# A change to a kernel

A Trainium2 kernel in raw Bass. Each change is traced through the code before it is run; then its result is given, and at the end why.

## The kernel

This version passes the check below. Parts that the changes do not touch are left out, as marked.

~~~python
from contextlib import ExitStack
import concourse.bass as bass
from concourse import mybir
F32 = mybir.dt.float32
F32R = mybir.dt.float32r
I32 = mybir.dt.int32
ALU = mybir.AluOpType
ACT = mybir.ActivationFunctionType
AX = mybir.AxisListType
P = 128
B, L = 2, 1024
H, C = 512, 4
D = H * C
NF = D // P
HC = H // P
NH, HD = 16, 32
# ... lines 17 to 20 left out
T = 512
NB = B * L // T
TT = T // P
KT = L // P
NA = (C - 1) * RH
ROWS = 128
HALF = ROWS // 2
WALL = H + ROWS
# ... lines 29 to 32 left out
class Count:
    def __init__(self, ctx, nc, name, per=1, unit=1, credit=0):
        self.sem = ctx.enter_context(nc.semaphore(name))
        self.per, self.unit, self.credit = per, unit, credit
    def at(self, i=0, k=1):
        assert not isinstance(k, int) or k * self.unit + self.credit > 0, "a wait's value stays positive"
        return i * (self.per * self.unit) + (k * self.unit + self.credit)
class Chain:
    def __init__(self, count):
        self.count, self.sem, self.step = count, count.sem, 0
# ... lines 43 to 52 left out
def setup_phase(nc, io, t):
    with ExitStack() as ctx:
        def ev(name, **k):
            return Count(ctx, nc, "s0_" + name, **k)
# ... lines 57 to 59 left out
        ang = ctx.enter_context(nc.sbuf_tensor("ang", [P, 2, B * KT, HD // 2], F32))
        turns = ctx.enter_context(nc.sbuf_tensor("turns", [P, 2, B * KT, HD // 2], F32))
# ... lines 62 to 65 left out
        loaded = ev("loaded", unit=16)
# ... lines 67 to 71 left out
        with nc.Block() as block:
# ... lines 73 to 77 left out
            def _(eng):
                for dst, src in loads:
                    eng.dma_start(dst, src).then_inc(loaded.sem, loaded.unit)
                eng.wait_ge(loaded.sem, loaded.at(k=len(loads)))
            @block.vector
            def _(eng):
# ... lines 84 to 90 left out
                eng.wait_ge(loaded.sem, loaded.at(k=len(loads)))
                eng.tensor_copy(pos_f[:], pos_i[:]).then_inc(dve_order.sem, 1)
                eng.wait_ge(dve_order.sem, dve_order.next(0))
                pb = pos_f[:].unsqueeze(2).to_broadcast([P, B * KT, HD // 2])
                ib = inv[:].unsqueeze(1).to_broadcast([P, B * KT, HD // 2])
# ... lines 96 to 140 left out
            def _(eng):
# ... lines 142 to 147 left out
                eng.wait_ge(loaded.sem, loaded.at(k=len(loads)))
# ... lines 149 to 158 left out
def read_phase(nc, io, t):
    with ExitStack() as ctx:
        def ev(name, **k):
            return Count(ctx, nc, "s1_" + name, **k)
# ... lines 163 to 169 stand in the diff
        ZH = [sb("ZH", [P, HC, T], F32R), nc.alloc_sbuf_tensor_at("ZH_last", [P, HC, T], F32R, offset=t["x_at"])]
        ZL = [sb("ZL", [P, HC, T], F32R), nc.alloc_sbuf_tensor_at("ZL_last", [P, HC, T], F32R, offset=t["x_at"] + 4 * HC * T)]
        R = sb("R", [P, 4, T])
        RT = sb("RT", [P, H])
        OUT = sb("OUT", [P, TT, H])
# ... lines 175 to 179 left out
        w_in, w_high, w_low = ev("w_in", per=4, unit=16), ev("w_high", per=3), ev("w_low", per=3)
        RAW = [SQY[:]] + [nc.alloc_sbuf_tensor_at(f"w_raw{o}", [P, HC, T], F32, offset=z_at + (o - 1) * 4 * HC * T)[:] for o in (1, 2)]
        def weights(k, o):
            return t[k][:, o * HC * H:(o + 1) * HC * H].rearrange("p (a n) -> p a n", a=HC)
        def z_place(n, s):
            return 1 if (n, s) == (NB - 1, 1) else 0
        xn_out = [ev(f"xn_out{a}", per=C, unit=16) for a in range(2)]
        xm, xv = ev("xm", per=2), ev("xv", per=HC + 1)
# ... lines 188 to 192 left out
        ys, z, zl = ev("ys", per=3), ev("z_and_high", per=6), ev("zl", per=3)
        X_COPIED, X_SQUARED, X_RSTD = (1, HC + 2), 2, HC + 3
        X_SCALED = HC
# ... lines 196 to 202 stand in the diff
        with nc.Block() as block:
            @block.gpsimd
            def _(eng):
                eng.wait_ge(w_in.sem, w_in.at(0, 4))
                for c in range(C):
                    eng.dma_start(*rows_of_x(t, io["x_c"], c, 1)).then_inc(x_in[1].sem, x_in[1].unit)
                for n in range(2, NB):
# ... lines 210 to 215 left out
            def _(eng):
                def store(n, s, tt):
                    if s:
                        eng.wait_ge(qk_ready.sem, qk_ready.at(n, (s - 1) * TT + tt + 1))
                    else:
                        eng.wait_ge(pjv_used.sem, pjv_used.at(n, tt + 1))
                    b, h = n // (L // T), n % (L // T)
                    eng.dma_start(io["qkv_s"][:, OUTPUT[s], b * (NH // 2):(b + 1) * (NH // 2), h * TT + tt:h * TT + tt + 1, :],
                                  OUT[:, tt].rearrange("p (h a d) -> p h a d", h=NH // 2, a=1)).then_inc(stored[tt].sem, stored[tt].unit)
                eng.wait_ge(x_in[0].sem, x_in[0].at(0, C))
                eng.dma_start(t["read1"][:], io["read1"]).then_inc(w_in.sem, w_in.unit)
                for o in range(3):
                    eng.dma_start(RAW[o], io["qkv"][:, o * HC * H:(o + 1) * HC * H].rearrange("p (a n) -> p a n", a=HC)).then_inc(w_in.sem, w_in.unit)
                for n in range(NB + 1):
                    for tt in range(TT if n else 0):
                        store(n - 1, 0, tt)
                    if n < NB:
                        eng.wait_ge(xn.sem, xn.at(n, X_SCALED + HC))
# ... lines 234 to 246 stand in the diff
                    for j in range(4):
                        mm = eng.matmul(ps[j * (P // 4):(j + 1) * (P // 4), bank], weights(j), tiles[:, j], start=start, stop=stop,
                                        skip_group_check=True)
# ... lines 250 to 252 left out
                def x_mean(n):
                    eng.wait_ge(x_in[n % 2].sem, x_in[n % 2].at(n // 2, C))
                    past(eng, x_act, n - 1, X_RSTD)
# ... lines 256 to 261 left out
                def x_var(n, g):
# ... lines 263 to 265 left out
                    quarters(XS, lambda j: t["ones_p"][:], SQX[g % 2], g == 0, g == HC - 1).then_inc(xv.sem, xv.unit)
                def x_var_close(n):
                    eng.wait_ge(x_act.sem, x_act.at(n, X_COPIED[1]))
                    close(XS, 0, xv)
                def read(n, s):
                    for hc in range(HC):
                        eng.wait_ge(xn.sem, xn.at(n, X_SCALED + hc + 1))
                        past(eng, y_in, n, s * HC + hc - 1)
                        if n + s + hc == 0:
                            eng.wait_ge(w_in.sem, w_in.at(0, 4))
                        quarters(RD[hc % 2], lambda j: t["read1"][:, 4 * hc + j, OUTPUT[s]], X[:, n % 2, 4 * hc:4 * hc + 4], True, True
                                 ).then_inc(rd.sem, rd.unit)
                def y_mean(n, s):
                    eng.wait_ge(y_in.sem, y_in.at(n, (s + 1) * HC))
                    past(eng, yc, n, s)
# ... lines 281 to 284 left out
                def y_var(n, s):
                    eng.wait_ge(y_act.sem, y_act.at(n, 3 * s + Y_SQUARED))
                    past(eng, y_act, n, 3 * s)
# ... lines 288 to 291 left out
                def project(n, s, first=0, last=TT):
# ... lines 293 to 298 left out
                    for tt in range(first, last):
                        k = s * TT + tt
                        bank = PJ[(n * 3 * TT + k) % NP]
                        before = (n * 3 * TT + k - NP) % (3 * TT)
                        m = n if k >= NP else n - 1
                        if before < TT:
                            past(eng, pjv_used, m, before + 1)
                        else:
                            past(eng, pjq_used, m, before - TT + 1)
                        step = 0
                        for ic in range(HC):
                            for zz, ww in ((ZH, "qkv_h"), (ZL, "qkv_h"), (ZH, "qkv_l")):
                                mm = eng.matmul(ps[:, bank], zz[place][:, ic, tt * P:(tt + 1) * P], t[ww][:, bass.ts(o * HC + ic, H)],
# ... lines 312 to 342 left out
                for n in range(1, NB + 1):
                    now, new = n < NB, n + 1 < NB
# ... lines 345 to 385 left out
            def _(eng):
# ... lines 387 to 393 left out
                def high(o):
                    eng.wait_ge(w_in.sem, w_in.at(0, 4))
                    eng.activation(weights("qkv_h", o), RAW[o], ACT.Copy).then_inc(w_high.sem, w_high.unit)
                def x_copy(n, k):
                    if k == 1:
                        eng.wait_ge(xm.sem, xm.at(n, 1))
                    else:
                        eng.wait_ge(xv.sem, xv.at(n, HC))
                    eng.activation(R[:, 0], ps[:, XS], ACT.Copy).then_inc(x_act.sem, x_act.unit)
                def x_square(n, g):
                    eng.wait_ge(xn.sem, xn.at(n, g + 1))
                    if g >= 2:
                        eng.wait_ge(xv.sem, xv.at(n, g - 1))
                    eng.activation(SQX[g % 2][:], X[:, n % 2, 4 * g:4 * g + 4], ACT.Square).then_inc(x_act.sem, x_act.unit)
                def x_rstd(n):
                    eng.wait_ge(xv.sem, xv.at(n, HC + 1))
# ... lines 410 to 436 left out
                def z_high(n, s):
# ... lines 438 to 440 left out
                    if z_place(n, s):
                        eng.wait_ge(xn_out[0].sem, xn_out[0].at(NB // 2 - 1, C))
                        eng.wait_ge(rd.sem, rd.at(NB - 2, 3 * HC))
# ... lines 444 to 446 left out
                def v_out(n, tt):
                    eng.wait_ge(pj.sem, pj.at(n, tt + 1))
                    past(eng, stored[tt], n - 1, 3)
                    eng.activation(OUT[:, tt], ps[:, PJ[(n * 3 * TT + tt) % NP]], ACT.Copy).then_inc(pjv_used.sem, pjv_used.unit)
# ... lines 451 to 541 left out
            def _(eng):
                def low(o):
# ... lines 544 to 566 left out
                def rope(n, s, tt):
                    k = s * TT + tt
                    eng.wait_ge(pj.sem, pj.at(n, k + 1))
                    src = ps[:, PJ[(n * 3 * TT + k) % NP]].rearrange("p (h d) -> p h d", h=NH)
                    tile = slice(n * TT + tt, n * TT + tt + 1)
                    cos = t["cos"][:, tile, :].to_broadcast([P, NH, HD])
                    sin = t["sin"][:, tile, :].to_broadcast([P, NH, HD])
                    a = OUT[:, tt].rearrange("p (h d) -> p h d", h=NH)
                    b = RT[:].rearrange("p (h d) -> p h d", h=NH)
                    hf = HD // 2
                    past(eng, qk_ready, n, k - TT)
                    eng.wait_ge(stored[tt].sem, stored[tt].at(n, s))
                    eng.tensor_tensor(a, src, cos, ALU.mult)
                    eng.tensor_tensor(b[:, :, 0:hf], src[:, :, hf:HD], sin[:, :, 0:hf], ALU.mult)
                    eng.tensor_tensor(b[:, :, hf:HD], src[:, :, 0:hf], sin[:, :, hf:HD], ALU.mult).then_inc(pjq_used.sem, pjq_used.unit)
                    eng.wait_ge(pjq_used.sem, pjq_used.at(n, k - TT + 1))
                    eng.tensor_tensor(OUT[:, tt], OUT[:, tt], RT[:], ALU.add).then_inc(qk_ready.sem, qk_ready.unit)
# ... lines 584 to 587 left out
                for o in range(3):
                    low(o)
# ... lines 590 to 599 left out
                for n in range(1, NB + 1):
                    now, new = n < NB, n + 1 < NB
# ... lines 602 to 626 left out
                    for tt in range(TT):
                        rope(n - 1, 2, tt)
# ... lines 629 to 631 left out
def attention_phase(nc, io, t):
    with ExitStack() as ctx:
        def ev(name, **k):
            return Count(ctx, nc, "s2_" + name, **k)
# ... lines 636 to 642 stand in the diff
        VO = [sb(f"v_ones{a}", [P, KT, 2, 2 * HD]) for a in range(2)]
        zeros = sb("zeros", [P, KT, 2, HD])
        MAXES = sb("maxes", [P, 2, KT, 2])
        NM = sb("neg_max", [P, 2, KT], F32R)
        NPT = 3
        PT = [sb(f"probs{a}", [P, 2, T]) for a in range(NPT)]
        RC = sb("recip", [P, 2, T])
        OT = [sb(f"heads_out{a}", [P, L]) for a in range(2)]
        ones = sb("ones_row", [STACK + 1, L])
        HF = NF // 2
        SIGN = [sb(f"sign_raw{a}", [P, HF, P]) for a in range(2)]
        SIGN_H, SIGN_L = ([sb(f"sign_{k}{a}", [P, HF, P], F32R) for a in range(2)] for k in ("high", "low"))
        APART, ONE, OTHER = sb("apart", [P, 2 * PAIRS]), sb("one", [P, 1]), sb("other", [P, 4])
        SIZE = sb("sign_low_size", [P, HF * P])
        WIDE = (2 * HC * P, WALL)
        WRAW = [sb(f"weight_raw{a}", [P, WIDE[a]]) for a in range(2)]
        WSPLIT = [sb(f"weight_split{a}", [P, 2, WIDE[a]], F32R) for a in range(2)]
        araw_at = (nc.sbuf_base + 31) // 32 * 32
        ARAW, ASPLIT = sb("wall_raw", [P, HC, WALL]), sb("wall_split", [P, HC, 2, WALL], F32R)
        ps = ctx.enter_context(nc.psum_tensor("ps2", [P, 8, 512], F32))
        TURN, MX, SC, O = (0, 1), (2, 3), 4, (6, 7)
        YH, YL = (nc.alloc_sbuf_tensor_at(f"y_first_{n}", [P, HC, T], F32R, offset=st_at + (6 * k + 2) * 4 * L) for k, n in enumerate(("high", "low")))
        YIN = ARAW[:, :, 0:T]
        ERAW = nc.alloc_sbuf_tensor_at("expand_raw", [ROWS, NX, P], F32, offset=araw_at)
# ... lines 667 to 669 left out
        MXP = [(e, q, a, min((q + 1) * P - a, T)) for e in range(2) for q in range(KT) for a in range(0, (q + 1) * P, T)]
        SCP = [(h, k, max(k * P, h * T), (h + 1) * T - max(k * P, h * T))
               for h in range(L // T) for k in range((h + 1) * TT)]
        NMX, NSC = len(MXP), len(SCP)
        HMX = NMX // 2
        last_of = [max(p for p, x in enumerate(SCP) if x[0] == h) + 1 for h in range(L // T)]
        loaded = [ev(f"loaded_{n}", unit=16) for n in "qkv"]
        high, low, v_in = ev("high", per=4), ev("low", per=2), ev("v_in")
# ... lines 678 to 684 left out
        stored = [ev(f"stored{a}", per=2, unit=16) for a in range(2)]
# ... lines 686 to 696 left out
        def past(eng, count, i, k=1):
            if i * count.per + k > 0:
                eng.wait_ge(count.sem, count.at(i, k) if k > 0 else count.at(0, i * count.per + k))
# ... lines 700 to 702 left out
        def front(n):
            return 0 <= n < PAIRS
        with nc.Block() as block:
            @block.sync
            def _(eng):
                def load(o, n):
                    eng.dma_start(G[o][:], io["qkv_s"][:, o, n:n + 1]).then_inc(loaded[o].sem, loaded[o].unit)
# ... lines 710 to 722 left out
                def store_heads(n):
                    eng.wait_ge(o_out.sem, o_out.at(n, 4))
                    for e in range(2):
                        eng.dma_start(io["y_s"][n * 2 + e:n * 2 + e + 1].rearrange("a d t -> (a d) t"), OT[n % 2][64 * e:64 * e + HD]
                                      ).then_inc(stored[n % 2].sem, stored[n % 2].unit)
                def load_operands(n):
                    eng.wait_ge(high.sem, high.at(n - 1, 4))
# ... lines 730 to 737 stand in the diff
                load_operands(1)
                eng.wait_ge(ones_in.sem, ones_in.at(k=2))
                for a in range(3):
# ... lines 741 to 744 left out
                for n in range(PAIRS + 1):
                    if front(n + 1):
                        eng.wait_ge(v_in.sem, v_in.at(n))
                        load(2, n + 1)
                    if n >= 2:
                        store_heads(n - 2)
                    if n == PAIRS - 4:
                        for a in range(2):
                            eng.wait_ge(stored[a].sem, stored[a].at(PAIRS // 4 - 1, 2))
                        eng.wait_ge(wall_expand_y_cut.sem, wall_expand_y_cut.at(k=4))
                        eng.dma_start(YIN, io["y_v"][:, 0:HC, 0:T]).then_inc(const_y_in.sem, const_y_in.unit)
                    if front(n):
# ... lines 757 to 762 stand in the diff
                        store_weights(1, n)
                        if n == 1:
                            eng.wait_ge(wall_expand_y_cut.sem, wall_expand_y_cut.at(k=2))
# ... lines 766 to 769 left out
                store_heads(PAIRS - 1)
                eng.wait_ge(wall_out.sem, wall_out.at())
                eng.wait_ge(const_y_in.sem, const_y_in.at(k=len(consts) + 2))
                for a in range(2):
                    eng.wait_ge(stored[a].sem, stored[a].at(PAIRS // 2 - 1, 2))
                    eng.wait_ge(sign_out[a].sem, sign_out[a].at(PAIRS - 1, 2))
                    eng.wait_ge(weight_out[a].sem, weight_out[a].at(PAIRS - 1))
            @block.gpsimd
            def _(eng):
                for a in range(2):
                    eng.memset(VO[a][:], 1.0)
                eng.memset(zeros[:], 0.0)
                eng.memset(MAXES[:], -3e38)
# ... lines 783 to 789 stand in the diff
                    eng.wait_ge(sign_in[e].sem, sign_in[e].at(n))
                    past(eng, sign_out[e], n - 1, 2)
                    eng.tensor_tensor(SIGN_H[e][:], SIGN[e][:], ONE[:].unsqueeze(2).to_broadcast([P, HF, P]), ALU.mult).then_inc(probed.sem, probed.unit)
                    eng.wait_ge(probed.sem, probed.at(n, 2 * e + 1))
                    past(eng, judged, n - 1, e + 1)
                    eng.tensor_tensor(SIGN_L[e][:], SIGN[e][:], SIGN_H[e][:].bitcast(F32), ALU.subtract).then_inc(probed.sem, probed.unit)
                def cut_weights(n, e):
                    eng.wait_ge(weight_in[e].sem, weight_in[e].at(n))
                    past(eng, weight_out[e], n - 1)
# ... lines 799 to 801 left out
                for n in range(PAIRS):
                    take_v(n)
                    if n == 2:
                        eng.wait_ge(const_y_in.sem, const_y_in.at(k=len(consts) + 1))
                        eng.tensor_tensor(t["expand"][:], ERAW[:], ONE[:].unsqueeze(2).to_broadcast([ROWS, NX, P]), ALU.mult).then_inc(wall_expand_y_cut.sem, wall_expand_y_cut.unit)
# ... lines 807 to 810 left out
                    if n == PAIRS - 1:
                        eng.wait_ge(const_y_in.sem, const_y_in.at(k=len(consts) + 2))
                        eng.wait_ge(sc.sem, sc.at(n - 2, 2 * NSC))
                        eng.tensor_tensor(YH[:], YIN, ONE[:].unsqueeze(2).to_broadcast([P, HC, T]), ALU.mult).then_inc(wall_expand_y_cut.sem, wall_expand_y_cut.unit)
                        eng.wait_ge(wall_expand_y_cut.sem, wall_expand_y_cut.at(k=5))
                        eng.tensor_tensor(YL[:], YIN, YH[:].bitcast(F32), ALU.subtract).then_inc(wall_expand_y_cut.sem, wall_expand_y_cut.unit)
                    for e in range(2):
# ... lines 818 to 823 stand in the diff
                        eng.tensor_tensor(ASPLIT[:, :, 1], ARAW[:], ASPLIT[:, :, 0].bitcast(F32), ALU.subtract).then_inc(wall_expand_y_cut.sem, wall_expand_y_cut.unit)
            @block.tensor
            def _(eng):
                def turn(n, j):
                    e, which, half = j // 4, j // 2 % 2, j % 2
                    if j in (0, 2):
                        eng.wait_ge(high.sem, high.at(n, j + 2))
                        eng.wait_ge(low.sem, low.at(n, j // 2 + 1))
                    if j == 0:
                        past(eng, (row_dve, row_act)[half], n - 1, 1)
                    elif j == 1:
                        past(eng, (row_dve, row_act)[half], n - 1, 1)
                    elif j < 6:
                        past(eng, (tr_dve, tr_act)[half], n, j // 2)
                    else:
                        past(eng, (tr_dve, tr_act)[half], n, 3)
                        past(eng, (row_dve, row_act)[half], n - 1, 2)
                    for tt in range(TT):
                        mm = eng.transpose(ps[0:STACK, TURN[half], tt * P:(tt + 1) * P].bitcast(F32R),
                                           S[which][:, half * TT + tt, e], t["ident_r"][:])
                    mm.then_inc(tr.sem, tr.unit)
                def maxima(n, m):
# ... lines 846 to 849 left out
                    past(eng, mx_read, n, m - 1)
# ... lines 851 to 858 left out
                def rows(n, e):
                    eng.wait_ge(nm.sem, nm.at(n, e + 1))
                    for half in range(2):
                        if e == 0:
                            past(eng, (tr_dve, tr_act)[half], n, 4)
                        elif front(n + 1):
                            past(eng, (tr_dve, tr_act)[half], n + 1, 3)
                        else:
                            past(eng, (row_dve, row_act)[half], n, 1)
                        for c in range(TT):
                            mm = eng.matmul(ps[0:1, TURN[half], c * P:(c + 1) * P], NM[:, e, half * TT + c:half * TT + c + 1], t["ident_r"][:],
                                            start=True, stop=True, skip_group_check=True)
                        mm.then_inc(row.sem, row.unit)
                def score(v, p, e):
# ... lines 873 to 878 left out
                    past(eng, ex, v, 2 * (p - 1) + e + 1)
# ... lines 880 to 886 left out
                def weigh(v, p):
# ... lines 888 to 890 left out
                    if k == 0:
                        past(eng, o_out, v - 1, 4 if h else 2)
                    c = q0 - h * T
                    for e in range(2):
                        eng.wait_ge(ex.sem, ex.at(v, 2 * p + e + 1))
                        mm = eng.matmul(ps[64 * e:64 * e + 2 * HD, O[h], c:c + w], VO[v % 2][:, k, e], PT[p % NPT][:, e, 0:w],
                                        start=k == 0, stop=p + 1 == last_of[h], skip_group_check=True)
                    mm.then_inc(pv.sem, pv.unit)
                def wall_sum(g):
                    eng.wait_ge(wall_expand_y_cut.sem, wall_expand_y_cut.at(k=6))
                    for e in (row_dve, row_act):
                        eng.wait_ge(e.sem, e.at(PAIRS - 1, 2))
                    eng.wait_ge(mx_read.sem, mx_read.at(PAIRS - 1, NMX))
                    if g == HC:
                        eng.wait_ge(wall_read_other.sem, wall_read_other.at(k=1))
                    rows = slice(g * P, (g + 1) * P) if g < HC else slice(H, WALL)
                    out = ps[0:P if g < HC else ROWS, WALL_BANK[g], 0:T]
# ... lines 908 to 916 left out
                for n in range(PAIRS + 1):
                    m = 0
                    for p in range(NSC):
# ... lines 920 to 931 left out
                        if n == PAIRS and p in WALL_AT:
# ... lines 933 to 938 left out
                weigh(PAIRS - 1, NSC - 1)
                eng.wait_ge(wall_read_other.sem, wall_read_other.at(k=HC + 3))
                eng.matmul(ps[:, 0, 0:1], t["ones_h"][:], OTHER[:, 0:1], start=True, stop=True).then_inc(wall_summed.sem, wall_summed.unit)
# ... lines 942 to 948 stand in the diff
                                       ).then_inc(high.sem, high.unit)
                def out(n, j):
                    e, which = j // 4, j // 2 % 2
# ... lines 952 to 956 left out
                def exp(v, p, e):
                    h, k, q0, w = SCP[p]
                    eng.wait_ge(sc.sem, sc.at(v, 2 * p + e + 1))
                    past(eng, pv, v, p + 1 - NPT)
                    eng.activation(PT[p % NPT][:, e, 0:w], ps[:, SC + e, 0:w], ACT.Exp, scale=HD ** -0.5).then_inc(ex.sem, ex.unit)
                def recip(v, h, e):
                    eng.wait_ge(pv.sem, pv.at(v, last_of[h]))
                    past(eng, o_out, v - 1, 2 * h + e + 1)
                    d = slice(64 * e, 64 * e + HD)
                    eng.activation(RC[d, h], ps[64 * e + HD:64 * e + 2 * HD, O[h]], ACT.Ln).then_inc(o_ln.sem, o_ln.unit)
                    eng.wait_ge(o_ln.sem, o_ln.at(v, 2 * h + e + 1))
                    eng.activation(RC[d, h], RC[d, h], ACT.Exp, scale=-1.0).then_inc(o_part.sem, o_part.unit)
                def judge(n, e):
                    eng.wait_ge(probed.sem, probed.at(n, 2 * e + 2))
                    past(eng, judged, n, e)
                    eng.activation(SIZE[:], SIGN_L[e][:].rearrange("p f o -> p (f o)").bitcast(F32), ACT.Abs,
                                   accum_out=APART[:, n * 2 + e:n * 2 + e + 1]).then_inc(judged.sem, judged.unit)
                def small_highs():
                    eng.wait_ge(wall_summed.sem, wall_summed.at(k=HC + 1))
                    eng.wait_ge(const_y_in.sem, const_y_in.at(k=len(consts) + 2))
                    for k, tile in enumerate(t["small_1"]):
# ... lines 978 to 985 left out
                for n in range(PAIRS + 1):
                    for p in range(NSC):
# ... lines 988 to 996 left out
                        if n == PAIRS and p - 1 in WALL_AT and WALL_AT[p - 1] == HC:
# ... lines 998 to 1006 left out
                for e in range(2):
                    recip(PAIRS - 1, 1, e)
            @block.vector
            def _(eng):
                eng.memset(ones[:], 1.0).then_inc(ones_in.sem, ones_in.unit)
                eng.wait_ge(ones_in.sem, ones_in.at(k=2))
                def take_low(n, o):
                    eng.wait_ge(high.sem, high.at(n, 2 * o + 2))
                    place = (2, 1)[o]
                    eng.tensor_tensor(S[o][:, :, :, place * HD:(place + 1) * HD], G[o][:].rearrange("p k (e d) -> p k e d", e=2),
                                      S[o][:, :, :, 0:HD].bitcast(F32), ALU.subtract).then_inc(low.sem, low.unit)
# ... lines 1018 to 1031 left out
                def head_out(v, h, e):
                    if h == 0 and e == 0:
                        past(eng, stored[v % 2], v // 2 - 1, 2)
                    eng.wait_ge(o_part.sem, o_part.at(v, 2 * h + e + 1))
                    d = slice(64 * e, 64 * e + HD)
                    eng.tensor_tensor(OT[v % 2][d, h * T:(h + 1) * T], ps[d, O[h]], RC[d, h], ALU.mult).then_inc(o_out.sem, o_out.unit)
                def wall_out(g):
# ... lines 1039 to 1041 left out
                    else:
                        eng.wait_ge(const_y_in.sem, const_y_in.at(k=len(consts) + 2))
                        eng.wait_ge(small_high.sem, small_high.at())
                        for k, tile in enumerate(t["small_1"]):
# ... lines 1046 to 1052 left out
                for n in range(PAIRS + 1):
                    m = 0
                    for p in range(NSC):
# ... lines 1056 to 1072 left out
                        if n == PAIRS and p - 1 in WALL_AT:
                            wall_out(WALL_AT[p - 1])
                for e in range(2):
                    head_out(PAIRS - 1, 1, e)
# ... lines 1077 to 1082 left out
                eng.wait_ge(judged.sem, judged.at(PAIRS - 1, 2))
# ... lines 1084 to 1088 left out
def block_phase(nc, io, t):
    with ExitStack() as ctx:
        def ev(name, **k):
            return Count(ctx, nc, "s3_" + name, **k)
        def sb(name, shape, dt=F32):
            return ctx.enter_context(nc.sbuf_tensor(name, shape, dt))
        KB = 1024
        EX, RW, GB, BIAS, DUB = (t[n] for n in ("expand", "read2", "read2_gb", "bias", "du_b"))
        RES = [sb(f"product_scaled{a}", [P, T]) for a in range(2)]
        R2 = [sb("rstd_gate", [P, T])] * (NB - 1) + [sb("rstd_gate_last", [P, T])]
        UW = 2 * HC * P
        def arena(name, kb):
# ... lines 1101 to 1117 stand in the diff
        YL, YH = ([in_u(f"y_{n}", 16 + 8 * k, [P, HC, T], F32R)] * NB for k, n in enumerate(("low", "high")))
        YL[1], YH[1] = (in_x(f"y_{n}_1", 8 * k, [P, HC, T], F32R) for k, n in enumerate(("low", "high")))
        Y = [in_u("Y2", 16, [P, 2, HC, T])] * NB
# ... lines 1121 to 1127 stand in the diff
            return HID_0 if v == 0 else HID_1 if v == 1 else HID
        H_COUNT, h_made = {}, [0, 0, 0]
        for v in range(NB):
            for c in range(C):
# ... lines 1132 to 1134 left out
            H_COUNT[v] = list(h_made)
        NQ = 4
        FQ = NF // NQ
        SH, SL = ([in_s(f"sign_{n}{q}", 8 * k + 2 * q, [P, FQ, P], F32R) for q in range(NQ)] for k, n in enumerate("hl"))
# ... lines 1139 to 1147 stand in the diff
            tiles["SK"] = small(f"SK_{name}", skip_at, [P, T])
# ... lines 1149 to 1155 stand in the diff
        NE = HC + 2 * C - 1
        def sign_bank(m):
            return F0 if m == 0 else (F0, SMALL)[(m - 1) % 2]
        TURNS = [(0, 0), (1, 0), (0, 1), (2, 0), (1, 1), (3, 0), (2, 1), (3, 1)]
# ... lines 1160 to 1162 left out
        y_in, w_in = ev("y_in", unit=16), ev("w_in", unit=16)
# ... lines 1164 to 1196 left out
            def at(self, place):
                while self.done < len(self.places) and self.places[self.done] <= place:
                    next(self.steps)
                    self.done += 1
# ... lines 1201 to 1203 left out
        with nc.Block() as block:
            @block.sync
            def _(eng):
                def load_weights(v, m):
                    a = m % 2
                    eng.wait_ge(up.sem, up.at(0, v * NM + m - 1))
                    eng.dma_start(U[a][:].bitcast(F32), io["up_s"][m]).then_inc(up_in[a].sem, up_in[a].unit)
                    eng.wait_ge(acc.sem, acc.at(0, v * NM + m - 1))
                    eng.dma_start(W[a][:].bitcast(F32), io["proj_s"][m]).then_inc(proj_in[a].sem, proj_in[a].unit)
# ... lines 1213 to 1221 left out
                for v in range(NB):
# ... lines 1223 to 1229 left out
                eng.wait_ge(w_in.sem, w_in.at(LAST - 1))
# ... lines 1231 to 1233 left out
            def _(eng):
                def program(with_low):
# ... lines 1236 to 1300 left out
                    def load_walls(v):
# ... lines 1302 to 1304 left out
                        eng.dma_start(WA[:].bitcast(F32), io["wall_s"]).then_inc(w_in.sem, w_in.unit)
                    def low(u, m):
# ... lines 1307 to 1397 left out
            def _(eng):
# ... lines 1399 to 1418 left out
                def walls(v):
                    for e in (yh, yl):
                        eng.wait_ge(e.sem, e.at(v))
                    eng.wait_ge(w_in.sem, w_in.at(0, max(v, 1)))
# ... lines 1423 to 1591 left out
            def _(eng):
# ... lines 1593 to 1603 left out
                def write(s, w, tiles, banks):
                    E0, E1, SP, RG, SK = (tiles[n] for n in ("E0", "E1", "SP", "RG", "SK"))
# ... lines 1606 to 1622 left out
                    eng.activation(SK[:], ps[:, banks[n % len(banks)]], ACT.Copy).then_inc(sk.sem, sk.unit)
# ... lines 1624 to 1661 left out
                def first_write(v):
# ... lines 1663 to 1669 left out
                    if v != 1:
                        eng.wait_ge(wr.sem, wr.at(s, 4))
                        eng.dma_start(U[0][:].bitcast(F32), io["up_s"][0]).then_inc(up_in[0].sem, up_in[0].unit)
                        eng.dma_start(W[0][:].bitcast(F32), io["proj_s"][0]).then_inc(proj_in[0].sem, proj_in[0].unit)
                        eng.wait_ge(h_out[2].sem, h_out[2].at(0, H_COUNT[v, 2]))
                        eng.wait_ge(y.sem, y.at(v, 3))
                        eng.dma_start(U[1][:].bitcast(F32), io["up_s"][1]).then_inc(up_in[1].sem, up_in[1].unit)
                        eng.dma_start(W[1][:].bitcast(F32), io["proj_s"][1]).then_inc(proj_in[1].sem, proj_in[1].unit)
# ... lines 1678 to 1696 left out
                def second_write(u):
# ... lines 1698 to 1712 left out
                    for g in range(4):
# ... lines 1714 to 1719 left out
                        eng.activation(SQ[u][g % 2][:], X2[u][:, d], ACT.Square).then_inc(sq2.sem, sq2.unit)
# ... lines 1721 to 1763 left out
            def _(eng):
# ... lines 1765 to 1806 left out
                def channel(s, c, h, o, tiles):
                    E, OG, DL, SK = [tiles["E0"], tiles["E1"]], tiles["OG"], tiles["DL"], tiles["SK"]
# ... lines 1809 to 1891 left out
                def second_write(u):
# ... lines 1893 to 1901 left out
                    yield from factors(s, 1, mlp[u], (X0, X1) if u == LAST else (F0,))
                    eng.wait_ge(o_1.sem, o_1.at(u))
                    for c in range(C):
                        h = X2[u][:, c * HC:(c + 1) * HC]
                        eng.wait_ge(h_back.sem, h_back.at(u, C))
                        yield from channel(s, c, h, O1[:], mlp[u])
                        piece = XP[u][c % 2]
# ... lines 1909 to 1966 left out
                for u in range(LAST):
                    inner(u + 1, Between(second_write(u), IN_INNER))
                    if u + 2 < NB:
# ... lines 1970 to 1972 left out
def build(nc, args):
    io = dict(args)
    io["x"] = args["x"].rearrange("f p t -> p f t")
    io["qkv_s"] = nc.dram_tensor("qkv_scratch", [P, 3, B * NH // 2, KT, 2 * HD], F32, kind="Internal").ap()
    io["y_s"] = nc.dram_tensor("y_scratch", [B * NH, HD, L], F32, kind="Internal").ap()
    io["y_v"] = io["y_s"].rearrange("(n q) d t -> (q d) n t", q=P // HD)
    io["out"] = args["out"].rearrange("f p t -> p f t")
    io["h_s"] = nc.dram_tensor("h_scratch", [NB, P, C, HC, T], F32, kind="Internal").ap()
    xn = nc.dram_tensor("xn_scratch", [NF, P, B * L], F32, kind="Internal").ap()
    io["xn"] = xn.rearrange("f p t -> p f t")
    for name, rows in (("x_c", args["x"]), ("xn_c", xn)):
        io[name] = [rows[c * HC:(c + 1) * HC].rearrange("a (j h) t -> h (a j) t", j=C) for c in range(C)]
    for name, shape in (("up_s", [NM, P, 2, 2 * HC * P]), ("proj_s", [NM, P, 2, WALL]), ("wall_s", [P, HC, 2, WALL]),
                        ("sign_h", [NF, P, NF, P]), ("sign_l", [NF, P, NF, P])):
        io[name] = nc.dram_tensor(name + "_scratch", shape, F32, kind="Internal").ap()
    with ExitStack() as ctx:
        def sb(name, shape, dt=F32):
            return ctx.enter_context(nc.sbuf_tensor(name, shape, dt))
        t = {
            "ones_d": sb("ones_d", [P, P]), "ones_h": sb("ones_h", [P, P]), "ones_p": sb("ones_p", [P, P // 4]), "ones_q": sb("ones_q", [P, P // 4]), "eps": sb("eps", [P, 1]),
            "ident_r": sb("ident_r", [P, P], F32R),
            "gate": sb("gate", [P, 2]), "sign_other": sb("sign_other", [P, 1], I32),
        }
        with ExitStack() as mid:
# ... lines 1997 to 2002 stand in the diff
                t["cos"] = sbf("cos", [P, B * KT, HD])
                t["sin"] = sbf("sin", [P, B * KT, HD])
                t["read1"] = sbf("read1", [P, NF, 3, P // C])
# ... lines 2006 to 2008 left out
                t["x_at"] = (nc.sbuf_base + 31) // 32 * 32
                t["X"] = sbf("X", [P, 2, NF, T])
                t["x_in"] = [Count(first, nc, f"x_in{half}", per=C, unit=16) for half in range(2)]
                setup_phase(nc, io, t)
                read_phase(nc, io, t)
            for name, shape in (("out_1", [P, HC, T]), ("read2", [P, HC, 2, C]),
                                ("read2_gb", [P, 2, 2, HC]), ("bias", [ROWS, 2]), ("du_b", [P, 2, HC])):
                t[name] = sbm(name + "_sb", shape)
            t["expand"] = sbm("expand_sb", [ROWS, NX, P], F32R)
            t["small_1"] = [sbm(f"small_1{k}", [ROWS, T], F32R) for k in "ab"]
            attention_phase(nc, io, t)
            block_phase(nc, io, t)
def layouts(x, pos_BxS, ctx_1024, g_xattn, g_ffn, L0_xattn_attn_read_w, L0_xattn_attn_read_g,
# ... lines 2022 to 2036 left out
    def small(w):
        a, bb, sk = w[:NA], w[NA:2 * NA], w[2 * NA:]
        order = [q.reshape(RH, C - 1, *q.shape[1:]).swapaxes(0, 1).reshape(NA, *q.shape[1:]) for q in (a, bb)]
        return np.concatenate([*order, sk])
    def wall(wod, wab):
        w = np.concatenate([wod[:H], spread(np.concatenate([wod[H:], small(wab)]))]).T
        return w.reshape(-1, P, WALL)
# ... lines 2044 to 2046 left out
    def expand(du_a, du_m):
# ... lines 2048 to 2054 left out
        low = np.roll(e, HALF, axis=0)
        low[HALF + P // 4:HALF + P // 4 + DR] = 0.0
        return e + low
# ... lines 2058 to 2062 left out
    return {
        "x": x.reshape(B * L, HC, P, C).transpose(3, 1, 2, 0).reshape(NF, P, B * L),
        "pos": pos_BxS.reshape(B * KT, P).T,
        "inv_freq": np.broadcast_to((1.0 / 10000.0 ** (np.arange(HD // 2, dtype=np.float32) / np.float32(HD // 2))
                                     ).astype(np.float32), (P, HD // 2)),
# ... lines 2068 to 2075 left out
        "qkv": L0_xattn_qkv_w.reshape(3, H, HC, P).transpose(3, 0, 2, 1).reshape(P, 3 * HC * H),
# ... lines 2077 to 2084 left out
def kernel(**inputs):
# ... lines 2086 to 2090 left out
    args = {k[3:]: nc.dram_tensor(k, v.shape, mybir.dt.from_np(v.dtype), kind="ExternalInput").ap()
            for k, v in arrays.items()}
    args["out"] = nc.dram_tensor("out", [NF, P, B * L], F32, kind="ExternalOutput").ap()
    build(nc, args)
    result = run_bass_kernel_spmd(nc, [arrays], core_ids=[0]).results[0]["out"]
    return result.reshape(C, HC, P, B, L).transpose(3, 4, 1, 2, 0).reshape(B, L, D)
~~~

## The check

Each version is built for the chip and then run in the instruction-level simulator with its race detector on. The run must end, and the outputs must be finite and agree with the reference within bounds. A version can fail by a data race, a semaphore race, a deadlock, NaN or inf, wrong values, a read of memory that it has not written, or a refusal by the build. The simulator fills memory that was never written with NaN and refuses most reads of bytes that still belong to an earlier tile. The race detector takes semaphore waits and drains, with what follows from them, as order. Queue order serves between TensorE's matmuls and transposes, except in the row-tile case below; on another engine it does not order a compute instruction's write after an earlier compute instruction's read, whatever the distance. It also counts as data races, when nothing orders them, two engines on one PSUM bank and 32-partition quadrant, reads included; two matmuls from different row tiles of one tiling mode into one bank and quadrant; and two Pool instructions in which different Q7 cores both read or both write the same 16 partitions, the cores being counted from each operand's start partition. A wait on an engine's compute instruction covers its earlier compute instructions. Most reads of SBUF or PSUM bytes last written under another tensor's name are refused, padding included.

## Change 1, to the kernel above

~~~diff
--- before.py
+++ after.py
@@ -163,7 +163,7 @@
         def sb(name, shape, dt=F32):
             return ctx.enter_context(nc.sbuf_tensor(name, shape, dt))
         X = t["X"]
-        SQX = [sb(f"SQX{a}", [P, HC, T]) for a in range(2)]
+        SQX = [sb("SQX0", [P, HC, T]), nc.alloc_sbuf_tensor_at("SQX1", [P, HC, T], F32, offset=t["early_at"])]
         SQY = sb("SQY", [P, HC, T])
         Y = sb("Y", [P, 3, HC, T])
         z_at = (nc.sbuf_base + 31) // 32 * 32
@@ -196,7 +196,7 @@
         Y_SQUARED, Y_COPIED, Y_RSTD = 1, 2, 3
         Z, Z_HIGH = 1, 2
         pj, pjv_used, pjq_used, qk_ready = ev("pj", per=3 * TT), ev("pjv_used", per=TT), ev("pjq_used", per=2 * TT), ev("qk_ready", per=2 * TT)
-        stored = [ev(f"stored{tt}", per=3, unit=16) for tt in range(TT)]
+        stored = t["qkv_stored"]
         def past(eng, count, i, k=1):
             if i * count.per + k > 0:
                 eng.wait_ge(count.sem, count.at(0, i * count.per + k))
@@ -234,13 +234,18 @@
                         for c in range(C):
                             src, dst = rows_of_x(t, io["xn_c"], c, n)
                             eng.dma_start(dst, src).then_inc(xn_out[n % 2].sem, xn_out[n % 2].unit)
+                    if n == NB:
+                        eng.wait_ge(xv.sem, xv.at(NB - 1, HC + 1))
+                        for tt in range(TT):
+                            eng.wait_ge(stored[tt].sem, stored[tt].at(L // T - 1, 3))
+                        for o in range(3):
+                            eng.dma_start(t["G"][o][:], io["qkv_s"][:, o, 0:1]).then_inc(w_in.sem, w_in.unit)
                     for s in (1, 2):
                         for tt in range(TT if n else 0):
                             store(n - 1, s, tt)
+                eng.wait_ge(w_in.sem, w_in.at(0, 7))
                 for half in range(2):
                     eng.wait_ge(xn_out[half].sem, xn_out[half].at(NB // 2 - 1, C))
-                for tt in range(TT):
-                    eng.wait_ge(stored[tt].sem, stored[tt].at(NB - 1, 3))
             @block.tensor
             def _(eng):
                 def quarters(bank, weights, tiles, start, stop):
@@ -636,7 +641,7 @@
         def sb(name, shape, dt=F32):
             return ctx.enter_context(nc.sbuf_tensor(name, shape, dt))
         PAIRS = B * NH // 2
-        G = [sb(f"G{n}", [P, KT, 2 * HD]) for n in "qkv"]
+        G = t["G"]
         S = [sb(f"stack_{n}", [P, KT, 2, STACK], F32R) for n in "qk"]
         st_at = (nc.sbuf_base + 31) // 32 * 32
         ST = [[[sb(f"turned_{n}{a}{e}", [STACK + 1, L], F32R) for e in range(2)] for a in range(3)] for n in "qk"]
@@ -730,8 +735,6 @@
                     eng.wait_ge(low.sem, low.at(n - 1, 2))
                     for o in range(2):
                         load(o, n)
-                for o in range(3):
-                    load(o, 0)
                 for e in range(2):
                     load_weights(e, 0)
                 eng.dma_start(ARAW[:], io["wall_a"]).then_inc(wall_in.sem, wall_in.unit)
@@ -757,6 +760,9 @@
                         store_weights(0, n)
                         if front(n + 1):
                             load_weights(0, n + 1)
+                    if n + 2 == PAIRS // 2:
+                        for tt in range(TT):
+                            eng.wait_ge(t["qkv_stored"][tt].sem, t["qkv_stored"][tt].at(NB - 1, 3))
                     if front(n + 2):
                         load_operands(n + 2)
                     if front(n):
@@ -783,7 +789,7 @@
                 eng.memset(ONE[:], 1.0).then_inc(ones_in.sem, ones_in.unit)
                 eng.wait_ge(ones_in.sem, ones_in.at(k=2))
                 def take_v(n):
-                    eng.wait_ge(loaded[2].sem, loaded[2].at(n))
+                    past(eng, loaded[2], n - 1)
                     past(eng, pv, n - 2, NSC)
                     eng.tensor_tensor(VO[n % 2][:, :, :, 0:HD], G[2][:].rearrange("p k (e d) -> p k e d", e=2), zeros[:], ALU.add).then_inc(v_in.sem, v_in.unit)
                 def probe(n, e):
@@ -818,6 +824,7 @@
                         probe(n, e)
                         cut_weights(n, e)
                     if n == 0:
+                        eng.wait_ge(low.sem, low.at(1, 2))
                         eng.wait_ge(wall_in.sem, wall_in.at())
                         eng.tensor_tensor(ASPLIT[:, :, 0], ARAW[:], ONE[:].unsqueeze(2).to_broadcast([P, HC, WALL]), ALU.mult).then_inc(wall_expand_y_cut.sem, wall_expand_y_cut.unit)
                         eng.wait_ge(wall_expand_y_cut.sem, wall_expand_y_cut.at(k=1))
@@ -942,7 +949,7 @@
             @block.scalar
             def _(eng):
                 def take_high(n, o):
-                    eng.wait_ge(loaded[o].sem, loaded[o].at(n))
+                    past(eng, loaded[o], n - 1)
                     past(eng, tr, n - 1, 8)
                     for j in ((0, 1), (0, 2))[o]:
                         eng.activation(S[o][:, :, :, j * HD:(j + 1) * HD], G[o][:].rearrange("p k (e d) -> p k e d", e=2), ACT.Copy
@@ -1101,17 +1108,19 @@
             base = (nc.sbuf_base + 31) // 32 * 32
             sb(name, [P, kb * KB // 4])
             return lambda n, at, shape, dt=F32: nc.alloc_sbuf_tensor_at(n, shape, dt, offset=base + int(at * KB))
+        def in_e(n, shape, dt=F32):
+            return nc.alloc_sbuf_tensor_at(n, shape, dt, offset=t["early_at"])
         in_x, in_b, in_z, in_u, in_v, in_s = (arena("place_" + n, kb) for n, kb in
-                                                    (("x", 32), ("b", 52), ("z", 32), ("u", 32), ("v", 13), ("s", 16)))
+                                                    (("x", 32), ("b", 52), ("z", 32), ("u", 32), ("v", 5), ("s", 16)))
         LAST = NB - 1
         ZH, ZL = in_z("ZH2", 0, [P, 2, HC, T], F32R), in_z("ZL2", 16, [P, 2, HC, T], F32R)
-        U = [in_u("up0", 0, [P, 2, UW], F32R), in_v("up1", 0, [P, 2, UW], F32R)]
-        W = [in_u("proj0", 8, [P, 2, WALL], F32R), in_v("proj1", 8, [P, 2, WALL], F32R)]
+        U = [in_u("up0", 0, [P, 2, UW], F32R), in_e("up1", [P, 2, UW], F32R)]
+        W = [in_u("proj0", 8, [P, 2, WALL], F32R), in_v("proj1", 0, [P, 2, WALL], F32R)]
         SG, PR = in_u("silu", 16, [P, T]), in_u("product", 18, [P, T])
         MH, ML = ([in_u(f"inner_{n}{a}", 20 + 2 * (2 * k + a), [P, T], F32R) for a in range(2)] for k, n in enumerate("hl"))
         O1, SM1 = t["out_1"], t["small_1"]
         WA = in_b("wall_a", 32, [P, HC, 2, WALL], F32R)
-        HID = [in_b("hidden0", 32, [P, HC, T]), in_b("hidden1", 40, [P, HC, T]), in_v("hidden2", 0, [P, HC, T])]
+        HID = [in_b("hidden0", 32, [P, HC, T]), in_b("hidden1", 40, [P, HC, T]), in_e("hidden2", [P, HC, T])]
         HID_0 = [in_s("hidden0_0", 0, [P, HC, T]), in_x("hidden1_0", 24, [P, HC, T]), HID[2]]
         HID_1 = [in_s("hidden0_1", 0, [P, HC, T]), in_s("hidden1_1", 8, [P, HC, T])]
         YIN = in_s("y_raw", 8, [P, HC, T])
@@ -1121,7 +1130,7 @@
         Y[1] = in_x("Y2_1", 0, [P, 2, HC, T])
         R = [in_b("rstd_read", 48, [P, 2, T])] * NB
         R[1] = in_x("rstd_read_1", 28, [P, 2, T])
-        SM0 = [[in_u("small_0a", 14, [ROWS, T], F32R), in_v("small_0b", 8, [ROWS, T], F32R)]] * NB
+        SM0 = [[in_u("small_0a", 14, [ROWS, T], F32R), in_v("small_0b", 0, [ROWS, T], F32R)]] * NB
         SM0[0], SM0[1] = SM1, SM1
         O0 = [O1, in_x("out_1_1", 16, [P, HC, T])]
         def pieces(v):
@@ -1139,9 +1148,9 @@
         X2 = [in_x("x2", 0, [P, NF, T])] * LAST + [in_z("x2_last", 0, [P, NF, T])]
         XL = [in_x("XL", 0, [P, NF, T], F32R)] * LAST + [in_z("XL_last", 0, [P, NF, T], F32R)]
         XH = [in_b("XH", 0, [P, NF, T], F32R)] * LAST + [in_u("XH_last", 0, [P, NF, T], F32R)]
-        XP = [[in_s(f"x_piece{a}", 8 * a, [P, HC, T]) for a in range(2)]] * LAST + [[in_v("x_piece_last0", 0, [P, HC, T]), in_b("x_piece_last1", 32, [P, HC, T])]]
+        XP = [[in_s(f"x_piece{a}", 8 * a, [P, HC, T]) for a in range(2)]] * LAST + [[in_e("x_piece_last0", [P, HC, T]), in_b("x_piece_last1", 32, [P, HC, T])]]
         SQ = [[in_b(f"sq{a}", 32 + 8 * a, [P, HC, T]) for a in range(2)]] * LAST
-        SQ.append([in_b("sq_last0", 32, [P, HC, T]), in_v("sq_last1", 0, [P, HC, T])])
+        SQ.append([in_b("sq_last0", 32, [P, HC, T]), in_e("sq_last1", [P, HC, T])])
         def work(name, big, small, at, sat, skip_at):
             tiles = {n: big(f"{n}_{name}", at + 8 * k, [P, HC, T]) for k, n in enumerate(("E0", "E1", "OG", "DL"))}
             tiles["SP"], tiles["RG"] = (small(f"{n}_{name}", sat + 6 * k, [P, 3, T]) for k, n in enumerate(("SP", "RG")))
@@ -1149,7 +1158,7 @@
             return tiles
         attn = work("attn", in_z, in_u, 0, 0, 12)
         mlp = [work("mlp", in_b, in_b, 0, 32, 44)] * LAST + [work("mlp_last", in_u, in_b, 0, 40, 0)]
-        mlp[LAST]["SK"] = in_v("SK_last", 8, [P, T])
+        mlp[LAST]["SK"] = in_v("SK_last", 0, [P, T])
         first = [attn, mlp[0], attn, attn]
         ps = ctx.enter_context(nc.psum_tensor("ps3", [P, 8, 512], F32))
         SMALL, X0, X1, F0 = 4, 5, 6, 7
@@ -1997,6 +2006,10 @@
             def sbm(name, shape, dt=F32):
                 return mid.enter_context(nc.sbuf_tensor(name, shape, dt))
             t["masks_r"] = sbm("masks_r", [P, 2, P], F32R)
+            t["early_at"] = (nc.sbuf_base + 31) // 32 * 32
+            sbm("early", [P, HC, T])
+            t["G"] = [nc.alloc_sbuf_tensor_at(f"G{n}", [P, KT, 2 * HD], F32, offset=t["early_at"] + 8 * KT * HD * k) for k, n in enumerate("qkv")]
+            t["qkv_stored"] = [Count(mid, nc, f"qkv_stored{tt}", per=3, unit=16) for tt in range(TT)]
             with ExitStack() as first:
                 def sbf(name, shape, dt=F32):
                     return first.enter_context(nc.sbuf_tensor(name, shape, dt))
~~~

### Trace

1. Hunks in order.
- Read phase: `SQX[1]` moves to `t["early_at"]`, 8 KiB.
- `stored` becomes `t["qkv_stored"]`, four counts with per=3, unit=16.
- Sync tail: at n == NB there are waits on `xv` and `stored`, then three DMAs into `t["G"]` counted on `w_in`. The tail gains `w_in.at(0, 7)` and loses `stored[tt].at(NB - 1, 3)`.
- Attention: `G = t["G"]`, and the `load(o, 0)` loop is removed.
- Sync waits for the stores at n + 2 == PAIRS // 2.
- `take_v` and `take_high` wait on `past(loaded, n - 1)`.
- Pool waits `low.at(1, 2)` before it writes ASPLIT.
- Block phase: arena v shrinks from 13 to 5 KiB. `up1`, `hidden2`, `x_piece_last0` and `sq_last1` go to early; `proj1`, `small_0b` and `SK_last` go to v offset 0.
- build: `early`, `G` and the four counts are made in `mid`.

2. Sizes at early. `SQX1` is 4*512*4 = 8192 B and `early` is the same. Each G is 8*64*4 = 2048 B, and the offset is 8*8*32*k = 2048k, so G ends at 6144. `up1` is 2*1024*4 = 8192 B. `proj1` is 2*640*4 = 5120 B, exactly 5 KiB. The old v tensors at 0 are all at early and those at 8 are all at v 0, so the old aliasing is kept.

3. Can the G load overwrite SQX1 while it is in use? Sync waits `xv.at(NB - 1, HC + 1)` = 3*5 + 5 = 20, the last value. Every `x_var` matmul that reads SQX1 precedes that increment, and each ACT square precedes its matmul. Closed.

4. Does the G load see finished scratch? Pair 0 has b = 0, written by n = 0 and 1. `stored[tt].at(1, 3)` = 48 + 48 = 96, which is six stores. Could later stores meet it? `rope` waits `stored[tt].at(n, s)` before it rewrites OUT, and `v_out` waits `past(eng, stored[tt], n - 1, 3)`. One store per tt is therefore in flight, and 96 is unambiguous. Stores of n = 3 write pairs 8 to 15, disjoint from pair 0.

5. `w_in` reaches 4*16 = 64, then 7*16 = 112. Can increments 5 to 7 meet a wait for 64? They are issued after xv = 20, and the tensor engine waited for 64 in `read(0, 0)` long before. The tail wait for 112 covers all three G loads, and the wait is on sync before the phase ends.

6. Attention counts. Pair 0 has no wait: `past(loaded, -1)` gives -1 + 1 = 0. Pair 1 waits for 16, the first `load(o, 1)`; pair 15 waits for 15*16. These agree with one increment per load from n = 1. G bytes were last written under the G names, so the reads are legal.

7. DRAM reads of the late pairs. At n = 6 sync waits `at(NB - 1, 3)` = 144 + 48 = 192 and then calls `load_operands(8)`; V of pair 8 is loaded at n = 7. Earlier iterations touch only pairs 0 to 7. The scratch side is closed.

8. The removed wait also protected the source of the stores, OUT. Which stores may be open at the end of the read phase? `rope(3, 2, tt)` waited for `stored.at(3, 2)`, so only `store(3, 2, tt)`, four DMAs reading `OUT[:, tt]`, are left. Neither `w_in` (its DMAs were issued before them) nor `xn_out` speaks of them. The read-phase memory is released, so the question is who writes OUT's bytes before n = 6.

9. Offsets from F, the end of `early`. Read side: cos 2048, sin 2048, read1 6144, the two qkv splits 49152 (their allocation is left out; the size follows from `weights`), X 65536. Then SQX0 8192, SQY 8192, Y 24576, ZH and ZL 16384, R 8192, RT 2048. OUT starts at 192512 and ends at 200704.

10. Attention side: out_1, read2, gb, bias, du_b and small_1 are 12544, plus 512*NX for expand. With STACK = 96, S is 12288 and ST 49152. VO 8192, zeros 2048, MAXES and NM 192, PT 12288, RC 4096, OT 8192, ones 4096, SIGN 8192, SIGN_H and SIGN_L 16384, small ones 192, SIZE 4096, WRAW 6656, WSPLIT 13312. ARAW starts at 161920 + 512*NX and ASPLIT ends at 192640 + 512*NX. ASPLIT thus runs 128 + 512*NX bytes into OUT. NX is left out. F is about 11104, so OUT ends near 211808 of about 212,800; unseen read-phase tensors could shift OUT by at most about 1 KiB, less than the overlap for any NX above 2. Attention fits for NX up to 17.

11. Does a line order Pool's ASPLIT writes after the four stores? Pool at n == 0 waits `low.at(1, 2)` and `wall_in.at()`. `low` leads back to `high`, then to `loaded` of pair 1, on its own semaphores. `wall_in` counts the ARAW load. Both come from DMAs that sync issued after the stores, but neither waits for `qkv_stored`. The only wait on it is sync's at n = 6.

12. Could a later DMA's completion stand for the stores? The Trainium skill's DMA page says completion is not FIFO per issuing engine and names the completion semaphore as the order an author has. It also says a semaphore write lands after earlier writes from the same SDMA engine, so with 128 partitions on both sides (k = 16) the chip probably is in order here. The check takes semaphore waits as order, and no wait names the stores' completion, so the pair looks unordered to it. This is the remaining uncertainty.

13. Deadlock by `low.at(1, 2)`? `load_operands(1)` stands before sync's loop and needs only `high` and `low` of pair 0. Pool has already issued `take_v(0)`, both probes and the weight cuts of pair 0. No printed line makes pair 1's lows depend on ASPLIT; their placement in the DVE loop is left out.

14. Weighing. The early slot, counts and block aliases hold. The fault met first is expected to be the DMA reads of OUT in `store(3, 2, tt)` against Pool's writes of the ASPLIT tail. The forecast is a data race, doubtful only in how the detector treats later DMAs from the same issuer.

Verdict before the run: it fails with a data race (chance of passing: 42 in 100).

### Result

The version passed the check. It also gave the right result on a Trainium2 chip.

## Why change 1 passed

A near version read memory that it had not written, or went out of bounds:

~~~text
RuntimeError: Attempt to read data for sbuf tensor Gq_2553 (id: 56) accessed memory that's potentially conflicting with
  - first_q_156 (line 167, 
~~~

From that version to this one:

~~~diff
--- before.py
+++ after.py
@@ -165,5 +165,4 @@
         X = t["X"]
         SQX = [sb("SQX0", [P, HC, T]), nc.alloc_sbuf_tensor_at("SQX1", [P, HC, T], F32, offset=t["early_at"])]
-        EARLY = [nc.alloc_sbuf_tensor_at(f"first_{n}", [P, KT, 2 * HD], F32, offset=t["early_at"] + 8 * KT * HD * k) for k, n in enumerate("qkv")]
         SQY = sb("SQY", [P, HC, T])
         Y = sb("Y", [P, 3, HC, T])
@@ -241,5 +240,5 @@
                             eng.wait_ge(stored[tt].sem, stored[tt].at(L // T - 1, 3))
                         for o in range(3):
-                            eng.dma_start(EARLY[o][:], io["qkv_s"][:, o, 0:1]).then_inc(w_in.sem, w_in.unit)
+                            eng.dma_start(t["G"][o][:], io["qkv_s"][:, o, 0:1]).then_inc(w_in.sem, w_in.unit)
                     for s in (1, 2):
                         for tt in range(TT if n else 0):
@@ -643,5 +642,5 @@
             return ctx.enter_context(nc.sbuf_tensor(name, shape, dt))
         PAIRS = B * NH // 2
-        G = [nc.alloc_sbuf_tensor_at(f"G{n}", [P, KT, 2 * HD], F32, offset=t["early_at"] + 8 * KT * HD * k) for k, n in enumerate("qkv")]
+        G = t["G"]
         S = [sb(f"stack_{n}", [P, KT, 2, STACK], F32R) for n in "qk"]
         st_at = (nc.sbuf_base + 31) // 32 * 32
@@ -2010,4 +2009,5 @@
             t["early_at"] = (nc.sbuf_base + 31) // 32 * 32
             sbm("early", [P, HC, T])
+            t["G"] = [nc.alloc_sbuf_tensor_at(f"G{n}", [P, KT, 2 * HD], F32, offset=t["early_at"] + 8 * KT * HD * k) for k, n in enumerate("qkv")]
             t["qkv_stored"] = [Count(mid, nc, f"qkv_stored{tt}", per=3, unit=16) for tt in range(TT)]
             with ExitStack() as first:
~~~

The early load holds for bytes, time and name. Before it, sync waits `xv.at(NB - 1, HC + 1)`, 20, so the last matmul reading `SQX1` is done, and `stored[tt].at(L // T - 1, 3)`, 96, covering the six stores per tile from n = 0 and 1. After it, `w_in.at(0, 7)`, 112, covers all three loads.

The name is what the near version got wrong. It wrote through `EARLY` (`first_q`) and read through a second tensor `Gq` at the same offset. The message names exactly those two, and the check refuses most reads of bytes last written under another name. Here `t["G"]` is made once and used by both the DMA and `G = t["G"]`.

The riskiest reuse is `OUT`: four `store(3, 2, tt)` may still be reading it when the read phase ends. Pool writes `ASPLIT` only after `low.at(1, 2)` and `wall_in.at()`. Both rest on loads that sync issued after those stores. The Trainium skill's DMA page says that, within a queue of one engine, a later descriptor's completion means an earlier one has finished reading. With 128 partitions outermost on both sides, all 16 engines are likely covered. Whether the detector used this or an order at the end of the block is not shown. Scratch reads of pairs 8 and up wait for 192.

The trace in hindsight. Step 12 went wrong. It cited that completion is not FIFO and that a semaphore write follows earlier writes, and it granted that the chip "probably is in order here". It then took the true remark "no wait names the stores' completion" as proof that "the pair looks unordered to it", and the check reported no such race. The hazard was a write after a DMA read: the stores only read `OUT`. The same DMA page says the earlier descriptor has finished reading when a later one completes, which is weaker than full completion and enough here. Step 11 had already found that `loaded` of pair 1 and `wall_in` come from DMAs issued by sync after the stores; joined with that rule and k = 16 on both sides, it supports the order on the chip that step 12 held probable. What the detector counts remained open, and the size of the overlap depends on NX, which is not printed.

Step 6 closed the name question in half a sentence, correctly, though it was the place where the near version failed. The counts 96, 112 and 192 and the printed byte sums recount correctly. The race named has no counterpart in the run: this version passed.

To carry over. When a load is moved ahead of a phase, check that its writer and its later reader use the same tensor object. When the wait on old stores moves later too, ask whether their source needs only finished reads, and whether a waited later DMA of the same queue covers every engine they used.
